# A change to a kernel

A Trainium2 kernel in raw Bass. Each change is traced through the code before it is run; then its result is given, and at the end why.

## The inputs

The reference program's inputs, by name, type and shape:

~~~text
x: float32 [4, 1024, 256]
ctx_1024: float32 [4, 77, 256]
L0_xattn_Wq: float32 [256, 256]
L0_xattn_bq: float32 [256]
L0_xattn_Wk: float32 [256, 256]
L0_xattn_bk: float32 [256]
L0_xattn_Wv: float32 [256, 256]
L0_xattn_bv: float32 [256]
L0_xattn_Wo: float32 [256, 256]
L0_xattn_bo: float32 [256]
L0_ffn_Wg: float32 [256, 8]
L0_ffn_W1: float32 [8, 256, 1024]
L0_ffn_b1: float32 [8, 1024]
L0_ffn_W2: float32 [8, 1024, 256]
L0_ffn_b2: float32 [8, 256]
~~~

## The kernel

This version passes the check below. Parts that the changes do not touch are left out, as marked.

~~~python
from contextlib import ExitStack
import concourse.bass as bass
from concourse import mybir
from concourse.alu_op_type import AluOpType as ALU
F32 = mybir.dt.float32
F32R = mybir.dt.float32r
BF16 = mybir.dt.bfloat16
I32 = mybir.dt.int32
U32 = mybir.dt.uint32
ACT = mybir.ActivationFunctionType
AX_X = mybir.AxisListType.X
P = 128
B, L, D = 4, 1024, 256
S, H = 77, 16
HD = D // H
SCALE = HD ** -0.5
EPS = 1e-5
E, HID, TOPK = 8, 1024, 2
NTOK = B * L
CAP = -(-NTOK * TOPK * 105 // (E * 100))
CH = 512
NCH = NTOK // CH
SUB = CH // P
KC = D // P
GH = 4
NG = H // GH
GROWS = GH * S
TL = [104, 102, 102]
TO = [0, 104, 206]
TW = max(TL)
NT = NG * len(TL)
TT = 120
XC = 3 * TT
NX = -(-CAP // XC)
ROW = D + 1 + E
BIG = 100000.0
KROWS = 3 * 2 * HD + H
T_Q, T_NEGMAX = 1, 8
T_MAX = (3, 3, 4, 4, 5, 6, 7, 7)
T_SPREAD, T_WO, T_X2T, T_LOGITS, T_EX, T_POS = 2, 3, 8, 9, 10, 11
def segments():
    out = []
    for hl in range(GH):
        for j in range(len(TL)):
            lo, hi = max(hl * S, TO[j]), min((hl + 1) * S, TO[j] + TL[j])
            if lo < hi:
                out.append((hl, j, lo - TO[j], lo - hl * S, hi - lo))
    return out
C_ID = 0
C_TRI = C_ID + P
C_SEL = C_TRI + P
C_BLK = C_SEL + 2 * P
C_ON = C_BLK + 8 * S
C_OH = C_ON + 3 * P
C_IO = C_OH + NT * TW
C_EB = C_IO + TOPK * SUB * E
C_START = C_EB + SUB * E
C_N = C_START + E
def constants(np):
# ... lines 60 to 73 left out
    c[:, C_IO:C_IO + TOPK * SUB * E] = np.tile(np.arange(E), TOPK * SUB)
    c[:, C_EB:C_EB + SUB * E] = np.tile(np.arange(E) * CAP + CAP, SUB)
# ... lines 76 to 78 left out
COUNTS = """xn_stats xn_mv xn_ve xn_rs xn_ready xt_psum xt_ready q_psum q_hi q_lo max_psum max_read negmax
    nmt_psum nmt_ready sc_psum p_ready pv_tile ou_ready dt_ready rd_ready rb_psum ot_ready wo_psum
    xr_bias x1_ready x1_stored x2_stats x2_mv x2_ve x2_rs x2_ready tok_ready x2t_psum x2t_ready lg_psum
    top_ready idx_ready idf_ready dif_ready ex_ready den_ready gate0 gate1 oh_ready gw_ready gate_row
    bothb_ready chosen carry_ready carryb_ready pos_psum over place pk_ready destf_ready dest_ready
    tok_row x_loaded xr_loaded kbm_loaded k_loaded0 k_loaded1 v_loaded0 v_loaded1 pool_set""".split()
EXPERT_COUNTS = """w_high w_split b1_loaded xt_psum xt_high xt_low h_psum h_high h_full h_low l2_done
    y_psum b2g_ready y_ready""".split()
def prime(eng, semaphores):
    for one in semaphores:
        eng.sem_inc(one, 1)
def after(count, primed=1):
    return (max(count, 0) if isinstance(count, int) else count) + primed
def scatter(pool, whole, slots, u, c):
    i, r = c // TOPK, c % TOPK
    pool.indirect_dma_start(
        slots[:, :], bass.IndirectOffsetOnAxis(ap=whole["dest"][:].bitcast(U32)[:, u, r, i:i + 1], axis=0),
        whole["row"][:, u, i, :], None, bounds_check=E * CAP - 1, oob_is_err=False).then_inc(whole["s_scat"][u], 16)
def build(nc, x, ctxT, watt, wg, bcols, brows, w1, b1, w2, b2, cst, out):
    slots = nc.dram_tensor("slots", (E * CAP, ROW), F32, kind="Internal").ap()
    with ExitStack() as top:
        sb = lambda name, shape, dt: top.enter_context(nc.sbuf_tensor(name, shape, dt))
        sem = lambda name: top.enter_context(nc.semaphore(name))
        whole = dict(
            cc=sb("cc", [P, C_N], F32), row=sb("row", [P, 2, SUB, ROW], F32), dest=sb("dest", [P, 2, TOPK, SUB], I32),
            w1raw=sb("w1raw", [P, KC, HID], F32), w2raw=sb("w2raw", [P, HID // P, D], F32), s_init=sem("s_init"), s_scat=[sem(f"s_scat{u}") for u in range(2)],
            s={n: sem("s_" + n) for n in COUNTS}, q_stacked=[sem(f"s_q_stacked{u}") for u in range(2)],
            e={n: sem("e_" + n) for n in EXPERT_COUNTS}, s_w=sem("e_weights"),
            x_in=[sem(f"e_x_in{i}") for i in range(NX)], added=[sem(f"e_added{i}") for i in range(NX)])
        passed = {n: sem("passed_" + n) for n in ("act", "dve", "pool")}
        banks = [top.enter_context(nc.psum_tensor(f"bank{i}", [P, 512], F32)) for i in range(8)]
        with ExitStack() as att:
            attention_and_routing(nc, att, whole, passed, banks, slots, x, ctxT, watt, wg, bcols, brows, w1, w2, cst, out)
        with ExitStack() as ffn:
            experts(nc, ffn, whole, passed, banks, slots, w1, b1, w2, b2, out)
def attention_and_routing(nc, ctx, whole, passed, banks, slots, x, ctxT, watt, wg, bcols, brows, w1, w2, cst, out):
    sb = lambda name, shape, dt: ctx.enter_context(nc.sbuf_tensor(name, shape, dt))
    sem = lambda name: ctx.enter_context(nc.semaphore(name))
    cc, s_init, s_scat = whole["cc"], whole["s_init"], whole["s_scat"]
    s, q_stacked = whole["s"], whole["q_stacked"]
    ident = cc[:, C_ID:C_ID + P]
    wq = sb("wq", [P, KC, D], F32)
# ... lines 121 to 126 left out
    kst = sb("kst", [KROWS, NT, TW], F32R)
    vst = sb("vst", [TW, NT, P], F32)
    vf = sb("vf", [S, B, D], F32)
    fill = sb("fill", [P, ROW], F32)
    k_tiles = nc.dram_tensor("k_tiles", (B, P, NT, TW), F32, kind="Internal").ap()
    k_diag = nc.dram_tensor("k_diag", (B, P, 2 * 8 * S), F32, kind="Internal").ap()
    kbm = sb("kbm", [P, 2, 8 * S], F32R)
# ... lines 134 to 151 left out
    NP = 4
    pr = sb("pr", [TW, NP, CH], F32)
    ou = sb("ou", [P, 2, CH], F32)
    dt = sb("dt", [P, CH], F32)
    row, dest = whole["row"], whole["dest"]
    top8 = sb("top8", [P, SUB, 8], F32)
    idx8 = sb("idx8", [P, SUB, 8], U32)
    idf = sb("idf", [P, TOPK, SUB], F32)
# ... lines 160 to 164 left out
    gw = sb("gw", [P, TOPK, SUB, E], F32)
# ... lines 166 to 173 left out
    tok = sb("tok", [P, SUB], I32)
    with ExitStack() as pre:
        psb = lambda name, shape, dt: pre.enter_context(nc.sbuf_tensor(name, shape, dt))
# ... lines 177 to 181 left out
        kl = psb("kl", [P, 2, B * S], F32R)
        kbh = psb("kbh", [P, B, 2, 8 * S], F32R)
        kbl = psb("kbl", [P, B, 2, 8 * S], F32R)
    c_names = """tables ctx wk ident cst wq rest small k v kf kh kl vf fill kbh kbl hot ones_set k_first k_first_low v_first
        diag kept kept_low""".split()
    cs = {n: sem("c_" + n) for n in c_names}
    with ExitStack() as start:
        block = start.enter_context(nc.Block())
        counts = [*s.values(), *q_stacked, *whole["e"].values(), whole["s_w"], *whole["x_in"]]
        @block.sync
        def _(sp):
            sp.dma_start(cx[:], ctxT).then_inc(cs["ctx"], 16)
            sp.dma_start(cc[:, 0:P], cst[:, 0:P]).then_inc(cs["ident"], 16)
        @block.scalar
        def _(act):
            act.dma_start(wkv[:], watt[:, 0:2]).then_inc(cs["wk"], 16)
            act.dma_start(bc[:], bcols).then_inc(cs["wk"], 16)
            act.dma_start(bv_row[:], brows[0:1, :].to_broadcast([P, D])).then_inc(cs["wk"], 16)
            prime(act, counts[4::5])
            act.wait_ge(cs["fill"], 2)
            act.activation(ex[:], half[:], ACT.Exp).then_inc(cs["tables"], 1)
        @block.tensor
        def _(pe):
            prime(pe, counts[0::5] + counts[1::5])
        @block.vector
        def _(dve):
            prime(dve, counts[2::5] + counts[3::5])
        @block.gpsimd
        def _(pool):
            pool.memset(fill[:], 0.0).then_inc(cs["fill"], 1)
            pool.memset(half[:], -0.5).then_inc(cs["fill"], 1)
            pool.wait_ge(cs["fill"], 2)
            pool.memset(fill[:].bitcast(I32)[:, D:D + 1], int(BIG)).then_inc(cs["fill"], 1)
    xr = sb("xr", [P, SUB, D], F32)
    rd = sb("rd", [P, CH], F32)
    ot = sb("ot", [P, 2, CH], F32)
    x1 = sb("x1", [P, SUB, D], F32)
    x2t = sb("x2t", [P, KC, CH], F32)
    QS = 16 * 19
    xv = x.rearrange("(c i p) d -> c p i d", i=SUB, p=P)
    ov = out.rearrange("(c i p) d -> c p i d", i=SUB, p=P)
    SC, PV = banks[4:6], banks[6:8]
    SLOT_ROWS = E * CAP // P
    FILLS = 6
    assert SLOT_ROWS * P * TOPK >= 0
    def steps(eng, step):
        for k in (-2, -1, 0):
            step(eng, k, k % 2, k // 2, True, k >= -1, k >= 0, False)
        with eng.Fori(0, NCH // 2 - 2) as b:
            step(eng, 2 * b + 1, 1, b, True, True, True, True)
            step(eng, 2 * b + 2, 0, b + 1, True, True, True, True)
        for k in range(NCH - 3, NCH + 1):
            step(eng, k, k % 2, k // 2, k < NCH - 2, k < NCH - 1, k < NCH, True)
    def bcast(ap, shape):
        return ap.to_broadcast(shape)
    with ExitStack() as main:
        block = main.enter_context(nc.Block())
        blk = cc[:, C_BLK:C_BLK + 616].rearrange("p (h s) -> p h s", h=8)
        def diagonal(eng, dst, src, b, m, ready):
            eng.tensor_tensor(dst[:, b, m, :].rearrange("p (h s) -> p h s", h=8),
                              src[:, m, b * S:b * S + S].rearrange("p (a s) -> p a s", a=1).to_broadcast([P, 8, S]),
                              blk, ALU.mult).then_inc(ready, 1)
        def first_keys(eng, r, part, loaded):
            for m in range(2):
                for t in range(3):
                    p0, lo = 64 * m + HD * t, GROWS * m + TO[t]
                    eng.dma_start(kst[r:r + 32, 3 * m + t:NT:6, 0:TL[t]].bitcast(F32),
                                  part[p0:p0 + 32, 0, :, lo:lo + TL[t]].bitcast(F32)).then_inc(loaded, 16)
        def keep_keys(eng, r, part, kept):
            for m in range(2):
                for t in range(3):
                    p0, lo = 64 * m + HD * t, GROWS * m + TO[t]
                    for half_ in range(2):
                        eng.dma_start(k_tiles[1:B, r:r + 32, 3 * m + t + 6 * half_, 0:TL[t]].rearrange("b r c -> r b c"),
                                      part[p0:p0 + 32, 1:B, half_, lo:lo + TL[t]].bitcast(F32)).then_inc(kept, 16)
        def values(eng, n, half_, loaded):
            t0, g0 = 6 * half_, 2 * half_
            for hl, t, p0, s0, rows in segments():
                src = vf[s0:s0 + rows, bass.ds(n, 1), 64 * g0:64 * g0 + 128].rearrange("p a (g w) -> p (a g) w", g=2)
                eng.dma_start(vst[p0:p0 + rows, t0 + t:t0 + 6:3, HD * hl:HD * hl + HD],
                              src[:, :, HD * hl:HD * hl + HD]).then_inc(loaded, 16)
        def sync_context(sp):
            sp.dma_start(wq[:], watt[:, 2]).then_inc(cs["wq"], 16)
            sp.dma_start(cc[:, P:C_N], cst[:, P:C_N]).then_inc(cs["cst"], 16)
            for dst, src in ((wo[:], watt[:, 3]), (wgs[:], wg), (bo_row[:], brows[1:2, :].to_broadcast([P, D]))):
                sp.dma_start(dst, src).then_inc(cs["rest"], 16)
            sp.wait_ge(cs["kbh"], 2)
            sp.dma_start(kbm[:].bitcast(F32), kbh[:, 0].bitcast(F32)).then_inc(s["kbm_loaded"], 16)
            for r in (0, 64):
                first_keys(sp, r, kbh, cs["k_first"])
        def pe_context(pe):
            pe.wait_ge(cs["ctx"], 16)
            pe.wait_ge(cs["wk"], 48)
            for m in range(2):
                for kc in range(KC):
                    mm = pe.matmul(banks[m][:, 0:B * S], wkv[:, 0, kc, P * m:P * m + P], cx[:, kc, :],
                                   start=(kc == 0), stop=(kc == KC - 1))
                mm.then_inc(cs["k"], 1)
        def pe_context_values(pe):
            for b in range(B):
                for kc in range(KC):
                    mm = pe.matmul(banks[4 + b][0:S, 0:D], cx[:, kc, b * S:b * S + S], wkv[:, 1, kc, :],
                                   start=(kc == 0), stop=(kc == KC - 1))
                mm.then_inc(cs["v"], 1)
        def act_context(act):
            act.wait_ge(cs["cst"], 16)
            act.activation(kst[96:112, :, :], cc[96:112, C_OH:C_OH + NT * TW].rearrange("p (t w) -> p t w", t=NT),
                           ACT.Copy).then_inc(cs["hot"], 1)
            for g in range(NG):
                act.activation(vst[:, 3 * g:3 * g + 3, :],
                               cc[0:TW, C_ON:C_ON + 3 * P].rearrange("p (j w) -> p j w", j=3), ACT.Copy)\
                   .then_inc(cs["ones_set"], 1)
            act.activation(tri[:], cc[:, C_TRI:C_TRI + P], ACT.Copy).then_inc(cs["small"], 1)
        def dve_context(dve):
# ... lines 296 to 301 left out
                dve.tensor_tensor(kl[:, m, :], kf[:, m, :], kh[:, m, :], ALU.subtract).then_inc(cs["kl"], 1)
# ... lines 303 to 305 left out
            for b in range(B):
                dve.wait_ge(cs["v"], b + 1)
                dve.tensor_tensor(vf[:, b, :], banks[4 + b][0:S, 0:D], bv_row[0:S, :], ALU.add).then_inc(cs["vf"], 1)
        def dve_context_rest(dve):
            for b in range(1, B):
                for m in range(2):
                    diagonal(dve, kbh, kh, b, m, cs["kbh"])
            dve.memset(ones[:], 1.0).then_inc(cs["small"], 1)
            dve.tensor_copy(carry[:], cc[:, C_START:C_START + E]).then_inc(s["carry_ready"], 1)
            dve.wait_ge(s["carry_ready"], after(1))
            dve.tensor_copy(carryb[:], carry[:]).then_inc(s["carryb_ready"], 1)
        def pool_context(pool):
            pool.wait_ge(cs["fill"], 3)
            done = E * CAP // P * P
            for i, (lo, hi) in enumerate(((done, done + 1), (done + 1, E * CAP))):
                pool.dma_start(slots[lo:hi, :], fill[0:hi - lo, :]).then_inc(s_scat[i], 16)
            pool.wait_ge(cs["cst"], 16)
            pool.wait_ge(cs["kl"], 2)
            for m in range(2):
                diagonal(pool, kbl, kl, 0, m, cs["kbl"])
            pool.wait_ge(cs["kbl"], 2)
            first_keys(pool, 32, kbl, cs["k_first_low"])
            pool.wait_ge(cs["vf"], B)
            pool.wait_ge(cs["ones_set"], NG)
            values(pool, 0, 0, cs["v_first"])
            pool.iota(tok[:], pattern=[[P, SUB]], base=0, channel_multiplier=1).then_inc(s["tok_ready"], 1)
            pool.memset(row[:, 1], 0.0).then_inc(s["pool_set"], 1)
            pool.memset(dest[:, 1], int(BIG)).then_inc(s["pool_set"], 1)
        def sync_step(sp, k, u, n, ln_on, a_on, b_on, f_on):
            a, j, v = k + 1, k - 1, 1 - u
            if f_on:
                sp.wait_ge(s["x1_ready"], after(SUB * j))
                sp.dma_start(xr[:], xv[j]).then_inc(s["xr_loaded"], 16)
            if ln_on:
                sp.wait_ge(s["xn_ready"], after(SUB * (a + 1)))
                sp.dma_start(xt[:], xv[a + 1]).then_inc(s["x_loaded"], 16)
            if ln_on and not a_on:
                sync_context(sp)
            if a_on and b_on and u == 1:
                sp.wait_ge(cs["diag"], 16)
                sp.wait_ge(s["max_psum"], after(SUB * NG * a))
                sp.dma_start(kbm[:].bitcast(F32).rearrange("p m c -> p (m c)"), k_diag[n + 1])\
                  .then_inc(s["kbm_loaded"], 16)
            if b_on and f_on and u == 0:
                stationary(sp, k, n, 1)
            if a_on:
                sp.wait_ge(s["q_lo"], after(2 * (a + 1)))
                sp.wait_ge(s["sc_psum"], after(NT * k))
                for m in range(2):
                    for t in range(3):
                        p0, place_ = 64 * m + HD * t, 2 * (3 * m + t)
                        for r, src in ((0, qh), (32, qh), (64, ql)):
                            sp.dma_start(qs[r:r + 32, v, place_:place_ + 2, :].bitcast(F32),
                                         src[p0:p0 + 32].bitcast(F32)).then_inc(q_stacked[v], 16)
            if f_on:
                sp.wait_ge(s["x1_ready"], after(SUB * (j + 1)))
                sp.dma_start(ov[j], x1[:]).then_inc(s["x1_stored"], 16)
            if a_on:
                sp.wait_ge(s["nmt_ready"], after(a + 1))
                sp.dma_start(qs[96:112, v, :, :].bitcast(F32),
                             bcast(nmt[:].bitcast(F32).rearrange("h (a c) -> h a c", a=1), [H, NT, CH])).then_inc(q_stacked[v], 16)
            if a_on and u == 1:
                if b_on:
                    stationary(sp, a, n + 1, 0)
                else:
                    sp.wait_ge(cs["vf"], B)
                    sp.wait_ge(cs["ones_set"], NG)
                    values(sp, 0, 1, s["v_loaded1"])
                    sp.wait_ge(cs["kbh"], 2 * B)
                    sp.dma_start(k_diag[1:B].rearrange("b p c -> p b c"),
                                 kbh[:, 1:B].bitcast(F32).rearrange("p b m c -> p b (m c)")).then_inc(cs["diag"], 16)
                    for r in (0, 64):
                        keep_keys(sp, r, kbh, cs["kept"])
            if a_on and not f_on:
                for part in range(FILLS * (k + 1) // 2, FILLS * (k + 2) // 2):
                    lo, hi = SLOT_ROWS * part // FILLS, SLOT_ROWS * (part + 1) // FILLS
                    sp.dma_start(slots[lo * P:hi * P, :].rearrange("(n p) r -> p n r", p=P),
                                 bcast(fill[:].rearrange("p (a r) -> p a r", a=1), [P, hi - lo, ROW])).then_inc(s_init, 16)
        def stationary(sp, c, n, half):
            t0 = 6 * half
            sp.wait_ge(cs["kept"], 16 * 24)
            sp.wait_ge(cs["kept_low"], 16 * 12)
            sp.wait_ge(s["sc_psum"], after(NT * (c - 1) + t0 + 6))
            for t in range(3):
                sp.dma_start(kst[0:96, t0 + t:t0 + 6:3, 0:TL[t]].bitcast(F32),
                             k_tiles[n, 0:96, t0 + t:t0 + 6:3, 0:TL[t]]).then_inc(s[f"k_loaded{half}"], 16)
            sp.wait_ge(s["pv_tile"], after(NT * (c - 1) + t0 + 6))
            values(sp, n, half, s[f"v_loaded{half}"])
        @block.sync
        def _(sp):
            steps(sp, sync_step)
            sp.dma_start(whole["w1raw"][:], w1[0]).then_inc(whole["s_w"], 16)
            sp.dma_start(whole["w2raw"][:], w2[0]).then_inc(whole["s_w"], 16)
            sp.wait_ge(s["x1_stored"], after(16 * NCH))
# ... lines 400 to 412 left out
        def pe_values(pe, k, n, t, first):
            g, w = t // 3, TL[t % 3]
            if t % 3 == 0:
                pe.wait_ge(s["ou_ready"], after(NG * k + g - 1))
            if first and t == 0:
                pe.wait_ge(cs["v_first"], 16 * 6)
            if t in (0, 6):
                pe.wait_ge(s[f"v_loaded{t // 6}"], after(16 * 6 * (n + t // 6)))
            pe.wait_ge(s["p_ready"], after(NT * k + t + 1))
            pe.matmul(PV[g % 2][:], vst[0:w, t, :], pr[0:w, t % NP, :], start=(t % 3 == 0), stop=(t % 3 == 2))\
              .then_inc(s["pv_tile"], 1)
        def pe_maxima(pe, a, ba, pair):
            for c in (2 * pair, 2 * pair + 1):
                i, g = c // NG, c % NG
                if c == 0:
                    pe.wait_ge(s["kbm_loaded"], after(16 * (ba + 1)))
                if c < 2:
                    pe.wait_ge(s["q_lo"], after(2 * (a + 1)))
                else:
                    pe.wait_ge(s["max_read"], after(SUB * NG * a + c - 1))
                pe.matmul(banks[2 + c % 2][:, 0:GROWS], qh[:, g // 2, P * i:P * i + P],
                          kbm[:, g // 2, GROWS * (g % 2):GROWS * (g % 2) + GROWS],
                          start=True, stop=True).then_inc(s["max_psum"], 1)
# ... lines 436 to 516 left out
        def _(pe):
            pe_context(pe)
            steps(pe, pe_step)
        def act_group(act, k, g):
            act.wait_ge(s["pv_tile"], after(NT * k + 3 * g + 3))
            act.wait_ge(s["rd_ready"], after(k))
            act.activation(dt[32 * g:32 * g + 32, :], PV[g % 2][64:96, :], ACT.Copy).then_inc(s["dt_ready"], 1)
            act.wait_ge(s["ot_ready"], after(2 * k))
            act.activation(ou[64 * (g % 2):64 * (g % 2) + 64, g // 2, :], PV[g % 2][0:64, :], ACT.Copy)\
               .then_inc(s["ou_ready"], 1)
# ... lines 527 to 565 left out
        def _(act):
            steps(act, act_step)
        def statistics(dve, src, c, stats, name, tiles):
            for i in tiles:
                if name == "x2":
                    dve.wait_ge(s["x1_ready"], after(SUB * c + i + 1))
                dve.wait_ge(s[name + "_mv"], after(SUB * c))
                dve.bn_stats(stats[:, i, :], src[:, i, :]).then_inc(s[name + "_stats"], 1)
        def aggregate(dve, c, stats, moments, name):
            dve.wait_ge(s[name + "_ready"], after(SUB * c))
            dve.wait_ge(s[name + "_stats"], after(SUB * (c + 1)))
            dve.sem_inc(passed["dve"], 1)
            for i in range(SUB):
                dve.bn_aggr(moments[:, i, :], stats[:, i, :]).then_inc(s[name + "_mv"], 1)
        def maxima(dve, a, pair):
            for c in (2 * pair, 2 * pair + 1):
                i, g = c // NG, c % NG
                dve.wait_ge(s["max_psum"], after(SUB * NG * a + c + 1))
                dve.tensor_reduce(mx[:, i, GH * g:GH * g + GH],
                                  banks[2 + c % 2][:, 0:GROWS].rearrange("p (h s) -> p h s", h=GH),
                                  AX_X, ALU.max).then_inc(s["max_read"], 1)
        def dve_step(dve, k, u, n, ln_on, a_on, b_on, f_on):
# ... lines 588 to 624 left out
            if a_on:
# ... lines 626 to 628 left out
                dve.wait_ge(s["nmt_psum"], after(a))
                dve.tensor_scalar(nm[:], mx[:], -1.0, None, ALU.mult).then_inc(s["negmax"], 1)
            if f_on:
                dve.wait_ge(s["x2_rs"], after(j + 1))
                dve.wait_ge(s_scat[v], after(16 * SUB * TOPK * n, 16))
                for i in range(SUB):
                    dve.tensor_scalar(row[:, v, i, 0:D], x1[:, i, :], mv2[:, i, 0:1], rs2[:, i:i + 1],
                                      ALU.subtract, ALU.mult).then_inc(s["x2_ready"], 1)
                dve.wait_ge(s["tok_ready"], after(j + 1))
                dve.tensor_copy(row[:].bitcast(I32)[:, v, :, D], tok[:]).then_inc(s["tok_row"], 1)
            if ln_on:
                dve.wait_ge(s["x_loaded"], after(16 * (a + 2)))
                statistics(dve, xt, a + 1, st, "xn", range(SUB))
                aggregate(dve, a + 1, st, mv, "xn")
            if f_on:
                dve.wait_ge(s["tok_row"], after(j + 1))
                dve.tensor_scalar(tok[:], tok[:], CH, None, ALU.add).then_inc(s["tok_ready"], 1)
                choose(dve, j)
            if ln_on:
# ... lines 648 to 687 left out
        def route(dve, j, v):
# ... lines 689 to 711 left out
            dve.tensor_tensor(over[:], ranks, cc[:, C_EB:C_EB + 32].rearrange("p (i e) -> p i e", e=E),
                              ALU.is_ge).then_inc(s["over"], 1)
            dve.wait_ge(s["gw_ready"], after(j + 1))
            dve.tensor_tensor(row[:, v, :, D + 1:ROW], gw[:, 0], gw[:, 1], ALU.add).then_inc(s["gate_row"], 1)
            dve.wait_ge(s["over"], after(j + 1))
            dve.wait_ge(s["pk_ready"], after(j))
            dve.scalar_tensor_tensor(out=place[:], in0=over[:], scalar=BIG, in1=ranks, op0=ALU.mult, op1=ALU.add)\
# ... lines 719 to 731 left out
        def _(dve):
            steps(dve, dve_step)
        def pool_step(pool, k, u, n, ln_on, a_on, b_on, f_on):
            a, j = k + 1, k - 1
            if f_on:
                pool.wait_ge(s["xr_loaded"], after(16 * (j + 1)))
                pool.tensor_tensor(xr[:], xr[:], bcast(bo_row[:].rearrange("p (a d) -> p a d", a=1), [P, SUB, D]),
                                   ALU.add).then_inc(s["xr_bias"], 1)
                pool.wait_ge(s_init, 16 * FILLS)
                pool.wait_ge(s["pool_set"], after(2))
                pool.wait_ge(s["tok_row"], after(j))
                pool.wait_ge(s["gate_row"], after(j))
                pool.wait_ge(s["dest_ready"], after(j))
                pool.sem_inc(passed["pool"], 1)
                for c in range(SUB * TOPK):
                    scatter(pool, whole, slots, u, c)
                variance_root(pool, j, mv2, ve2, rs2, "x2")
            if ln_on:
                variance_root(pool, a + 1, mv, ve, rs, "xn")
                if not a_on:
                    pool_context(pool)
                elif not b_on:
                    for b in range(1, B):
                        for m in range(2):
                            diagonal(pool, kbl, kl, b, m, cs["kbl"])
                    pool.wait_ge(cs["kbl"], 2 * B)
                    keep_keys(pool, 32, kbl, cs["kept_low"])
        def variance_root(pool, c, moments, plus, root, name):
            pool.wait_ge(s[name + "_rs"], after(c))
            pool.wait_ge(s[name + "_mv"], after(SUB * (c + 1)))
            pool.sem_inc(passed["pool"], 1)
            pool.tensor_scalar(plus[:], moments[:, :, 1], EPS, None, ALU.add).then_inc(s[name + "_ve"], 1)
            pool.wait_ge(s[name + "_ve"], after(c + 1))
            pool.wait_ge(s[name + "_ready"], after(SUB * c))
            pool.tensor_tensor(root[:], plus[:], half[:], ALU.pow).then_inc(s[name + "_rs"], 1)
        @block.gpsimd
        def _(pool):
            steps(pool, pool_step)
def experts(nc, ctx, whole, passed, banks, slots, w1, b1, w2, b2, out):
    sb = lambda name, shape, dt: ctx.enter_context(nc.sbuf_tensor(name, shape, dt))
    ident = whole["cc"][:, C_ID:C_ID + P]
    w1raw, w2raw = whole["w1raw"], whole["w2raw"]
    MT = HID // P
    sizes = [[min(TT, CAP - XC * c - TT * t) for t in range(3)] for c in range(NX)]
    STEPS = NX * MT
# ... lines 777 to 780 left out
    w2l = [sb(f"w2l{i}", [P, MT, D], F32R) for i in range(2)]
    b1s = sb("b1s", [P, E, MT], F32)
    b2r = sb("b2r", [TT, E, D], F32)
    xin = [sb(f"xin{i}", [TT, 3, ROW], F32) for i in range(NX)]
    xh = sb("xh", [P, 2, KC, XC], F32R)
    xl = sb("xl", [P, 2, KC, XC], F32R)
    NH = 4
# ... lines 788 to 790 left out
    b2g = sb("b2g", [TT, 2, 3, D], F32)
    ys = sb("ys", [TT, 2, 3, D], F32)
    XT, HB, YB = banks[0:2], [banks[2], banks[3], banks[7]], banks[4:7]
    s, x_in, added, s_w = whole["e"], whole["x_in"], whole["added"], whole["s_w"]
    block = ctx.enter_context(nc.Block())
    def pairs(eng, turn):
        with eng.Fori(0, E // 2 - 1) as b:
            turn(eng, b, False)
        turn(eng, E // 2 - 1, True)
    def chunks(b, last):
        for eo in range(2):
            for c in range(NX):
                e = 2 * b + eo
                yield e, eo, c, NX * e + c, not (last and eo == 1 and c == NX - 1)
    def gate_of(e, c, t, z):
        return xin[c][0:z, t, bass.ds(D + 1 + e, 1)]
    def sync_pair(sp, b, last):
        for e, eo, c, q, _ in chunks(b, last):
            sp.wait_ge(added[c], after(48 * e, 16))
            lo, two, z = e * CAP + XC * c, 2 * TT, sizes[c][2]
            front = slots[bass.ds(lo, two), :].rearrange("(t p) r -> p t r", p=TT)
            sp.dma_start(xin[c][:, 0:2, :], front).then_inc(x_in[c], 16)
            sp.dma_start(xin[c][0:z, 2, :], slots[bass.ds(lo + two, z), :]).then_inc(x_in[c], 16)
            if c == 0 and not (last and eo == 1):
                sp.wait_ge(s["w_split"], after(2 * (e + 1)))
                sp.dma_start(w1raw[:], w1[e + 1]).then_inc(s_w, 16)
                sp.dma_start(w2raw[:], w2[e + 1]).then_inc(s_w, 16)
    @block.sync
    def _(sp):
        sp.dma_start(b1s[:], b1).then_inc(s["b1_loaded"], 16)
        for u in range(2):
            sp.wait_ge(whole["s_scat"][u], after(16 * SUB * TOPK * (NCH // 2 + u), 16))
        pairs(sp, sync_pair)
    def transpose_x(pe, e, c, q):
        pe.wait_ge(x_in[c], after(32 * (e + 1)))
        for kc in range(KC):
            for t, z in enumerate(sizes[c]):
                mm = pe.transpose(XT[kc][:, TT * t:TT * t + z], xin[c][0:z, t, P * kc:P * kc + P], ident[0:z, 0:z])
            mm.then_inc(s["xt_psum"], 1)
    def layer1(pe, e, eo, c, q, m):
        n, at, g = sum(sizes[c]), MT * c + m, STEPS * e + MT * c + m
        o = HB[at % 3][:, 0:n]
# ... lines 833 to 861 left out
        for e, eo, c, q, follows in chunks(b, last):
# ... lines 863 to 870 left out
        for one in behind:
            layer2(pe, *one)
    @block.tensor
    def _(pe):
        transpose_x(pe, 0, 0, 0)
        pairs(pe, pe_pair)
    def round_x(act, c, q, x0):
        n = sum(sizes[c])
        act.wait_ge(s["h_psum"], after(MT * (q - 1)))
        for kc in range(KC):
            act.wait_ge(s["xt_psum"], after(KC * q + kc + 1))
            act.activation(xh[:, x0, kc, 0:n], XT[kc][:, 0:n], ACT.Copy).then_inc(s["xt_high"], 1)
    def act_pair(act, b, last):
        for e, eo, c, q, follows in chunks(b, last):
# ... lines 885 to 896 left out
    def _(act):
        act.wait_ge(s["b1_loaded"], after(16))
        round_x(act, 0, 0, 0)
        pairs(act, act_pair)
    def split_weights(dve, e, eo, part):
        raw, high, low = ((w1raw, w1h, w1l), (w2raw, w2h, w2l))[part // 2]
        if part % 2 == 0:
            dve.wait_ge(s_w, after(32 * (e + 1)))
            dve.wait_ge(s["l2_done"], after(STEPS * (e - 1)))
            dve.tensor_copy(high[eo][:], raw[:]).then_inc(s["w_high"], 1)
        else:
            dve.wait_ge(s["w_high"], after(2 * e + part // 2 + 1))
            dve.tensor_tensor(low[eo][:], raw[:], high[eo][:], ALU.subtract).then_inc(s["w_split"], 1)
    def rest_x(dve, c, q, x0):
        n = sum(sizes[c])
        for kc in range(KC):
            dve.wait_ge(s["xt_high"], after(KC * q + kc + 1))
            dve.tensor_tensor(xl[:, x0, kc, 0:n], XT[kc][:, 0:n], xh[:, x0, kc, 0:n], ALU.subtract)\
               .then_inc(s["xt_low"], 1)
    def outputs(dve, e, eo, c, q):
        y0 = (NX * eo + c) % 2
        dve.wait_ge(s["l2_done"], after(MT * (q + 1)))
        dve.wait_ge(s["b2g_ready"], after(3 * (q + 1)))
        if c >= 2:
            dve.wait_ge(added[c - 2], after(48 * (e + 1), 16))
        else:
            dve.wait_ge(added[c + 1], after(48 * e, 16))
        for t, z in enumerate(sizes[c]):
            dve.scalar_tensor_tensor(out=ys[0:z, y0, t, :], in0=YB[t][0:z, 0:D], scalar=gate_of(e, c, t, z),
                                     in1=b2g[0:z, y0, t, :], op0=ALU.mult, op1=ALU.add).then_inc(s["y_ready"], 1)
    def dve_pair(dve, b, last):
        behind = None
        for e, eo, c, q, follows in chunks(b, last):
# ... lines 930 to 944 left out
    def _(dve):
        for part in range(4):
            split_weights(dve, 0, 0, part)
        rest_x(dve, 0, 0, 0)
        pairs(dve, dve_pair)
    def pool_pair(pool, b, last):
        for e, eo, c, q, _ in chunks(b, last):
            y0 = (NX * eo + c) % 2
            pool.wait_ge(s["y_ready"], after(3 * q))
            pool.wait_ge(x_in[c], after(32 * (e + 1)))
            pool.sem_inc(passed["pool"], 1)
            for t, z in enumerate(sizes[c]):
                pool.tensor_tensor(b2g[0:z, y0, t, :], b2r[0:z, e, :], gate_of(e, c, t, z).to_broadcast([z, D]),
                                   ALU.mult).then_inc(s["b2g_ready"], 1)
            for t, z in enumerate(sizes[c]):
                if t == 0 and c == 0:
                    for before in range(NX):
                        pool.wait_ge(added[before], after(48 * e, 16))
                pool.wait_ge(s["y_ready"], after(3 * q + t + 1))
                pool.sem_inc(passed["pool"], 1)
                pool.indirect_dma_start(
                    out[:, :], bass.IndirectOffsetOnAxis(ap=xin[c][0:z, t, D:D + 1].bitcast(U32), axis=0),
                    ys[0:z, y0, t, :], None, bounds_check=NTOK - 1, oob_is_err=False,
                    compute_op=ALU.add).then_inc(added[c], 16)
    @block.gpsimd
    def _(pool):
        for c in range(SUB * TOPK):
            scatter(pool, whole, slots, (NCH - 1) % 2, c)
        part = TT // NX
        for c in range(NX):
            pool.dma_start(b2r[part * c:part * c + part], b2[:, :].rearrange("(a e) d -> a e d", a=1)
                           .to_broadcast([part, E, D])).then_inc(added[c], 16)
        for c in range(NX):
            pool.wait_ge(added[c], 16)
        pairs(pool, pool_pair)
        for c in range(NX):
            pool.wait_ge(added[c], after(48 * E, 16))
def kernel(**inputs):
    import numpy as np
# ... lines 984 to 987 left out
    rows = lambda w: w.reshape(-1, P, w.shape[-1]).transpose(1, 0, 2)
# ... lines 989 to 1004 left out
    aps = {k: nc.dram_tensor(k, v.shape, F32, kind="ExternalInput").ap() for k, v in arrays.items()}
    out = nc.dram_tensor("out", (NTOK, D), F32, kind="ExternalOutput").ap()
# ... lines 1007 to 1010 left out
~~~

## The check

Each version is built for the chip and then run in the instruction-level simulator with its race detector on. The run must end, and the outputs must be finite and agree with the reference within bounds. A version can fail by a data race, a semaphore race, a deadlock, NaN or inf, wrong values, a read of memory that it has not written, or a refusal by the build. The simulator fills memory that was never written with NaN and refuses most reads of bytes that still belong to an earlier tile.

## Change 1, to the kernel above

~~~diff
--- before.py
+++ after.py
@@ -32,7 +32,7 @@
 TT = 120
 XC = 3 * TT
 NX = -(-CAP // XC)
-ROW = D + 1 + E
+ROW = D + E
 BIG = 100000.0
 KROWS = 3 * 2 * HD + H
 T_Q, T_NEGMAX = 1, 8
@@ -82,39 +82,41 @@
     top_ready idx_ready idf_ready dif_ready ex_ready den_ready gate0 gate1 oh_ready gw_ready gate_row
     bothb_ready chosen carry_ready carryb_ready pos_psum over place pk_ready destf_ready dest_ready
     tok_row x_loaded xr_loaded kbm_loaded k_loaded0 k_loaded1 v_loaded0 v_loaded1 pool_set""".split()
-EXPERT_COUNTS = """w_high w_split b1_loaded xt_psum xt_high xt_low h_psum h_high h_full h_low l2_done
+EXPERT_COUNTS = """w_high w_split b1_loaded xt_psum xt_high xt_low h_psum h_high h_full h_low x_clear l2_done
     y_psum b2g_ready y_ready""".split()
 def prime(eng, semaphores):
     for one in semaphores:
         eng.sem_inc(one, 1)
 def after(count, primed=1):
     return (max(count, 0) if isinstance(count, int) else count) + primed
-def scatter(pool, whole, slots, u, c):
+def scatter(pool, whole, slot_token, u, c):
     i, r = c // TOPK, c % TOPK
     pool.indirect_dma_start(
-        slots[:, :], bass.IndirectOffsetOnAxis(ap=whole["dest"][:].bitcast(U32)[:, u, r, i:i + 1], axis=0),
-        whole["row"][:, u, i, :], None, bounds_check=E * CAP - 1, oob_is_err=False).then_inc(whole["s_scat"][u], 16)
+        slot_token[:, :], bass.IndirectOffsetOnAxis(ap=whole["dest"][:].bitcast(U32)[:, u, r, i:i + 1], axis=0),
+        whole["number"][:, u, i:i + 1], None, bounds_check=E * CAP - 1, oob_is_err=False).then_inc(whole["s_scat"][u], 16)
 def build(nc, x, ctxT, watt, wg, bcols, brows, w1, b1, w2, b2, cst, out):
-    slots = nc.dram_tensor("slots", (E * CAP, ROW), F32, kind="Internal").ap()
+    slot_token = nc.dram_tensor("slot_token", (E * CAP, 1), I32, kind="Internal").ap()
+    rows = nc.dram_tensor("rows", (NTOK, ROW), F32, kind="Internal").ap()
     with ExitStack() as top:
         sb = lambda name, shape, dt: top.enter_context(nc.sbuf_tensor(name, shape, dt))
         sem = lambda name: top.enter_context(nc.semaphore(name))
         whole = dict(
-            cc=sb("cc", [P, C_N], F32), row=sb("row", [P, 2, SUB, ROW], F32), dest=sb("dest", [P, 2, TOPK, SUB], I32),
-            w1raw=sb("w1raw", [P, KC, HID], F32), w2raw=sb("w2raw", [P, HID // P, D], F32), s_init=sem("s_init"), s_scat=[sem(f"s_scat{u}") for u in range(2)],
+            cc=sb("cc", [P, C_N], F32), number=sb("number", [P, 2, SUB], I32), dest=sb("dest", [P, 2, TOPK, SUB], I32),
+            w1raw=sb("w1raw", [P, KC, HID], F32), w2raw=sb("w2raw", [P, HID // P, D], F32), row_stored=[sem(f"s_row_stored{u}") for u in range(2)], s_scat=[sem(f"s_scat{u}") for u in range(2)],
             s={n: sem("s_" + n) for n in COUNTS}, q_stacked=[sem(f"s_q_stacked{u}") for u in range(2)],
             e={n: sem("e_" + n) for n in EXPERT_COUNTS}, s_w=sem("e_weights"),
-            x_in=[sem(f"e_x_in{i}") for i in range(NX)], added=[sem(f"e_added{i}") for i in range(NX)])
+            x_in=[sem(f"e_x_in{i}") for i in range(NX)],
+            tok_in=[sem(f"e_tok_in{i}") for i in range(NX)], added=[sem(f"e_added{i}") for i in range(NX)])
         passed = {n: sem("passed_" + n) for n in ("act", "dve", "pool")}
         banks = [top.enter_context(nc.psum_tensor(f"bank{i}", [P, 512], F32)) for i in range(8)]
         with ExitStack() as att:
-            attention_and_routing(nc, att, whole, passed, banks, slots, x, ctxT, watt, wg, bcols, brows, w1, w2, cst, out)
+            attention_and_routing(nc, att, whole, passed, banks, slot_token, rows, x, ctxT, watt, wg, bcols, brows, w1, w2, cst, out)
         with ExitStack() as ffn:
-            experts(nc, ffn, whole, passed, banks, slots, w1, b1, w2, b2, out)
-def attention_and_routing(nc, ctx, whole, passed, banks, slots, x, ctxT, watt, wg, bcols, brows, w1, w2, cst, out):
+            experts(nc, ffn, whole, passed, banks, slot_token, rows, w1, b1, w2, b2, out)
+def attention_and_routing(nc, ctx, whole, passed, banks, slot_token, rows, x, ctxT, watt, wg, bcols, brows, w1, w2, cst, out):
     sb = lambda name, shape, dt: ctx.enter_context(nc.sbuf_tensor(name, shape, dt))
     sem = lambda name: ctx.enter_context(nc.semaphore(name))
-    cc, s_init, s_scat = whole["cc"], whole["s_init"], whole["s_scat"]
+    cc, s_scat, row_stored = whole["cc"], whole["s_scat"], whole["row_stored"]
     s, q_stacked = whole["s"], whole["q_stacked"]
     ident = cc[:, C_ID:C_ID + P]
     wq = sb("wq", [P, KC, D], F32)
@@ -127,7 +129,7 @@
     kst = sb("kst", [KROWS, NT, TW], F32R)
     vst = sb("vst", [TW, NT, P], F32)
     vf = sb("vf", [S, B, D], F32)
-    fill = sb("fill", [P, ROW], F32)
+    nobody = sb("nobody", [32, E * CAP // 32], I32)
     k_tiles = nc.dram_tensor("k_tiles", (B, P, NT, TW), F32, kind="Internal").ap()
     k_diag = nc.dram_tensor("k_diag", (B, P, 2 * 8 * S), F32, kind="Internal").ap()
     kbm = sb("kbm", [P, 2, 8 * S], F32R)
@@ -153,7 +155,8 @@
     pr = sb("pr", [TW, NP, CH], F32)
     ou = sb("ou", [P, 2, CH], F32)
     dt = sb("dt", [P, CH], F32)
-    row, dest = whole["row"], whole["dest"]
+    row = sb("row", [P, 2, SUB, ROW], F32)
+    dest, number = whole["dest"], whole["number"]
     top8 = sb("top8", [P, SUB, 8], F32)
     idx8 = sb("idx8", [P, SUB, 8], U32)
     idf = sb("idf", [P, TOPK, SUB], F32)
@@ -187,7 +190,7 @@
     cs = {n: sem("c_" + n) for n in c_names}
     with ExitStack() as start:
         block = start.enter_context(nc.Block())
-        counts = [*s.values(), *q_stacked, *whole["e"].values(), whole["s_w"], *whole["x_in"]]
+        counts = [*s.values(), *q_stacked, *whole["e"].values(), whole["s_w"], *whole["tok_in"], *row_stored]
         @block.sync
         def _(sp):
             sp.dma_start(cx[:], ctxT).then_inc(cs["ctx"], 16)
@@ -208,10 +211,8 @@
             prime(dve, counts[2::5] + counts[3::5])
         @block.gpsimd
         def _(pool):
-            pool.memset(fill[:], 0.0).then_inc(cs["fill"], 1)
+            pool.memset(nobody[:], int(BIG)).then_inc(cs["fill"], 1)
             pool.memset(half[:], -0.5).then_inc(cs["fill"], 1)
-            pool.wait_ge(cs["fill"], 2)
-            pool.memset(fill[:].bitcast(I32)[:, D:D + 1], int(BIG)).then_inc(cs["fill"], 1)
     xr = sb("xr", [P, SUB, D], F32)
     rd = sb("rd", [P, CH], F32)
     ot = sb("ot", [P, 2, CH], F32)
@@ -220,10 +221,8 @@
     QS = 16 * 19
     xv = x.rearrange("(c i p) d -> c p i d", i=SUB, p=P)
     ov = out.rearrange("(c i p) d -> c p i d", i=SUB, p=P)
+    rv = rows.rearrange("(c i p) d -> c p i d", i=SUB, p=P)
     SC, PV = banks[4:6], banks[6:8]
-    SLOT_ROWS = E * CAP // P
-    FILLS = 6
-    assert SLOT_ROWS * P * TOPK >= 0
     def steps(eng, step):
         for k in (-2, -1, 0):
             step(eng, k, k % 2, k // 2, True, k >= -1, k >= 0, False)
@@ -310,15 +309,18 @@
             for b in range(1, B):
                 for m in range(2):
                     diagonal(dve, kbh, kh, b, m, cs["kbh"])
+            for b in range(1, B):
+                for m in range(2):
+                    diagonal(dve, kbl, kl, b, m, cs["kbl"])
             dve.memset(ones[:], 1.0).then_inc(cs["small"], 1)
             dve.tensor_copy(carry[:], cc[:, C_START:C_START + E]).then_inc(s["carry_ready"], 1)
             dve.wait_ge(s["carry_ready"], after(1))
             dve.tensor_copy(carryb[:], carry[:]).then_inc(s["carryb_ready"], 1)
         def pool_context(pool):
-            pool.wait_ge(cs["fill"], 3)
-            done = E * CAP // P * P
-            for i, (lo, hi) in enumerate(((done, done + 1), (done + 1, E * CAP))):
-                pool.dma_start(slots[lo:hi, :], fill[0:hi - lo, :]).then_inc(s_scat[i], 16)
+            pool.wait_ge(cs["fill"], 2)
+            table = slot_token.rearrange("(p n) o -> p (n o)", p=32)
+            for i in range(2):
+                pool.dma_start(table[16 * i:16 * i + 16], nobody[16 * i:16 * i + 16]).then_inc(s_scat[i], 16)
             pool.wait_ge(cs["cst"], 16)
             pool.wait_ge(cs["kl"], 2)
             for m in range(2):
@@ -329,7 +331,7 @@
             pool.wait_ge(cs["ones_set"], NG)
             values(pool, 0, 0, cs["v_first"])
             pool.iota(tok[:], pattern=[[P, SUB]], base=0, channel_multiplier=1).then_inc(s["tok_ready"], 1)
-            pool.memset(row[:, 1], 0.0).then_inc(s["pool_set"], 1)
+            pool.memset(number[:, 1], 0).then_inc(s["pool_set"], 1)
             pool.memset(dest[:, 1], int(BIG)).then_inc(s["pool_set"], 1)
         def sync_step(sp, k, u, n, ln_on, a_on, b_on, f_on):
             a, j, v = k + 1, k - 1, 1 - u
@@ -342,7 +344,7 @@
             if ln_on and not a_on:
                 sync_context(sp)
             if a_on and b_on and u == 1:
-                sp.wait_ge(cs["diag"], 16)
+                sp.wait_ge(cs["diag"], 16 * (B - 1))
                 sp.wait_ge(s["max_psum"], after(SUB * NG * a))
                 sp.dma_start(kbm[:].bitcast(F32).rearrange("p m c -> p (m c)"), k_diag[n + 1])\
                   .then_inc(s["kbm_loaded"], 16)
@@ -372,15 +374,15 @@
                     sp.wait_ge(cs["ones_set"], NG)
                     values(sp, 0, 1, s["v_loaded1"])
                     sp.wait_ge(cs["kbh"], 2 * B)
-                    sp.dma_start(k_diag[1:B].rearrange("b p c -> p b c"),
-                                 kbh[:, 1:B].bitcast(F32).rearrange("p b m c -> p b (m c)")).then_inc(cs["diag"], 16)
-                    for r in (0, 64):
-                        keep_keys(sp, r, kbh, cs["kept"])
-            if a_on and not f_on:
-                for part in range(FILLS * (k + 1) // 2, FILLS * (k + 2) // 2):
-                    lo, hi = SLOT_ROWS * part // FILLS, SLOT_ROWS * (part + 1) // FILLS
-                    sp.dma_start(slots[lo * P:hi * P, :].rearrange("(n p) r -> p n r", p=P),
-                                 bcast(fill[:].rearrange("p (a r) -> p a r", a=1), [P, hi - lo, ROW])).then_inc(s_init, 16)
+                    sp.dma_start(k_diag[1].rearrange("p (m c) -> p m c", m=2), kbh[:, 1].bitcast(F32)).then_inc(cs["diag"], 16)
+                    keep_keys(sp, 0, kbh, cs["kept"])
+            if b_on and not f_on:
+                for b in range(2, B):
+                    sp.dma_start(k_diag[b].rearrange("p (m c) -> p m c", m=2), kbh[:, b].bitcast(F32)).then_inc(cs["diag"], 16)
+                keep_keys(sp, 64, kbh, cs["kept"])
+            if f_on:
+                sp.wait_ge(s["gate_row"], after(j + 1))
+                sp.dma_start(rv[j], row[:, v]).then_inc(row_stored[v], 16)
         def stationary(sp, c, n, half):
             t0 = 6 * half
             sp.wait_ge(cs["kept"], 16 * 24)
@@ -631,11 +633,12 @@
             if f_on:
                 dve.wait_ge(s["x2_rs"], after(j + 1))
                 dve.wait_ge(s_scat[v], after(16 * SUB * TOPK * n, 16))
+                dve.wait_ge(row_stored[v], after(16 * (n - 1) if u == 0 else 16 * n))
                 for i in range(SUB):
                     dve.tensor_scalar(row[:, v, i, 0:D], x1[:, i, :], mv2[:, i, 0:1], rs2[:, i:i + 1],
                                       ALU.subtract, ALU.mult).then_inc(s["x2_ready"], 1)
                 dve.wait_ge(s["tok_ready"], after(j + 1))
-                dve.tensor_copy(row[:].bitcast(I32)[:, v, :, D], tok[:]).then_inc(s["tok_row"], 1)
+                dve.tensor_copy(number[:, v], tok[:]).then_inc(s["tok_row"], 1)
             if ln_on:
                 dve.wait_ge(s["x_loaded"], after(16 * (a + 2)))
                 statistics(dve, xt, a + 1, st, "xn", range(SUB))
@@ -712,7 +715,7 @@
             dve.tensor_tensor(over[:], ranks, cc[:, C_EB:C_EB + 32].rearrange("p (i e) -> p i e", e=E),
                               ALU.is_ge).then_inc(s["over"], 1)
             dve.wait_ge(s["gw_ready"], after(j + 1))
-            dve.tensor_tensor(row[:, v, :, D + 1:ROW], gw[:, 0], gw[:, 1], ALU.add).then_inc(s["gate_row"], 1)
+            dve.tensor_tensor(row[:, v, :, D:ROW], gw[:, 0], gw[:, 1], ALU.add).then_inc(s["gate_row"], 1)
             dve.wait_ge(s["over"], after(j + 1))
             dve.wait_ge(s["pk_ready"], after(j))
             dve.scalar_tensor_tensor(out=place[:], in0=over[:], scalar=BIG, in1=ranks, op0=ALU.mult, op1=ALU.add)\
@@ -737,23 +740,20 @@
                 pool.wait_ge(s["xr_loaded"], after(16 * (j + 1)))
                 pool.tensor_tensor(xr[:], xr[:], bcast(bo_row[:].rearrange("p (a d) -> p a d", a=1), [P, SUB, D]),
                                    ALU.add).then_inc(s["xr_bias"], 1)
-                pool.wait_ge(s_init, 16 * FILLS)
+                pool.wait_ge(s_scat[0], 16)
+                pool.wait_ge(s_scat[1], 16)
                 pool.wait_ge(s["pool_set"], after(2))
                 pool.wait_ge(s["tok_row"], after(j))
-                pool.wait_ge(s["gate_row"], after(j))
                 pool.wait_ge(s["dest_ready"], after(j))
                 pool.sem_inc(passed["pool"], 1)
                 for c in range(SUB * TOPK):
-                    scatter(pool, whole, slots, u, c)
+                    scatter(pool, whole, slot_token, u, c)
                 variance_root(pool, j, mv2, ve2, rs2, "x2")
             if ln_on:
                 variance_root(pool, a + 1, mv, ve, rs, "xn")
                 if not a_on:
                     pool_context(pool)
                 elif not b_on:
-                    for b in range(1, B):
-                        for m in range(2):
-                            diagonal(pool, kbl, kl, b, m, cs["kbl"])
                     pool.wait_ge(cs["kbl"], 2 * B)
                     keep_keys(pool, 32, kbl, cs["kept_low"])
         def variance_root(pool, c, moments, plus, root, name):
@@ -767,7 +767,7 @@
         @block.gpsimd
         def _(pool):
             steps(pool, pool_step)
-def experts(nc, ctx, whole, passed, banks, slots, w1, b1, w2, b2, out):
+def experts(nc, ctx, whole, passed, banks, slot_token, rows, w1, b1, w2, b2, out):
     sb = lambda name, shape, dt: ctx.enter_context(nc.sbuf_tensor(name, shape, dt))
     ident = whole["cc"][:, C_ID:C_ID + P]
     w1raw, w2raw = whole["w1raw"], whole["w2raw"]
@@ -781,6 +781,7 @@
     w2l = [sb(f"w2l{i}", [P, MT, D], F32R) for i in range(2)]
     b1s = sb("b1s", [P, E, MT], F32)
     b2r = sb("b2r", [TT, E, D], F32)
+    tkn = [sb(f"tkn{i}", [TT, 3], I32) for i in range(NX)]
     xin = [sb(f"xin{i}", [TT, 3, ROW], F32) for i in range(NX)]
     xh = sb("xh", [P, 2, KC, XC], F32R)
     xl = sb("xl", [P, 2, KC, XC], F32R)
@@ -791,7 +792,7 @@
     b2g = sb("b2g", [TT, 2, 3, D], F32)
     ys = sb("ys", [TT, 2, 3, D], F32)
     XT, HB, YB = banks[0:2], [banks[2], banks[3], banks[7]], banks[4:7]
-    s, x_in, added, s_w = whole["e"], whole["x_in"], whole["added"], whole["s_w"]
+    s, x_in, tok_in, added, s_w = whole["e"], whole["x_in"], whole["tok_in"], whole["added"], whole["s_w"]
     block = ctx.enter_context(nc.Block())
     def pairs(eng, turn):
         with eng.Fori(0, E // 2 - 1) as b:
@@ -803,14 +804,14 @@
                 e = 2 * b + eo
                 yield e, eo, c, NX * e + c, not (last and eo == 1 and c == NX - 1)
     def gate_of(e, c, t, z):
-        return xin[c][0:z, t, bass.ds(D + 1 + e, 1)]
+        return xin[c][0:z, t, bass.ds(D + e, 1)]
     def sync_pair(sp, b, last):
         for e, eo, c, q, _ in chunks(b, last):
             sp.wait_ge(added[c], after(48 * e, 16))
             lo, two, z = e * CAP + XC * c, 2 * TT, sizes[c][2]
-            front = slots[bass.ds(lo, two), :].rearrange("(t p) r -> p t r", p=TT)
-            sp.dma_start(xin[c][:, 0:2, :], front).then_inc(x_in[c], 16)
-            sp.dma_start(xin[c][0:z, 2, :], slots[bass.ds(lo + two, z), :]).then_inc(x_in[c], 16)
+            sp.dma_start(tkn[c][:, 0:2], slot_token[bass.ds(lo, two), :].rearrange("(t p) o -> p (t o)", p=TT),
+                         allow_slow_non_contiguous=True).then_inc(tok_in[c], 16)
+            sp.dma_start(tkn[c][0:z, 2:3], slot_token[bass.ds(lo + two, z), :]).then_inc(tok_in[c], 16)
             if c == 0 and not (last and eo == 1):
                 sp.wait_ge(s["w_split"], after(2 * (e + 1)))
                 sp.dma_start(w1raw[:], w1[e + 1]).then_inc(s_w, 16)
@@ -820,9 +821,10 @@
         sp.dma_start(b1s[:], b1).then_inc(s["b1_loaded"], 16)
         for u in range(2):
             sp.wait_ge(whole["s_scat"][u], after(16 * SUB * TOPK * (NCH // 2 + u), 16))
+            sp.wait_ge(whole["row_stored"][u], after(16 * NCH // 2))
         pairs(sp, sync_pair)
     def transpose_x(pe, e, c, q):
-        pe.wait_ge(x_in[c], after(32 * (e + 1)))
+        pe.wait_ge(x_in[c], 48 * (e + 1))
         for kc in range(KC):
             for t, z in enumerate(sizes[c]):
                 mm = pe.transpose(XT[kc][:, TT * t:TT * t + z], xin[c][0:z, t, P * kc:P * kc + P], ident[0:z, 0:z])
@@ -947,11 +949,21 @@
             split_weights(dve, 0, 0, part)
         rest_x(dve, 0, 0, 0)
         pairs(dve, dve_pair)
+    def gather(pool, e, c):
+        pool.wait_ge(tok_in[c], after(32 * (e + 1)))
+        pool.sem_inc(passed["pool"], 1)
+        for t, z in enumerate(sizes[c]):
+            pool.indirect_dma_start(
+                xin[c][0:z, t, :], None, rows[:, :],
+                bass.IndirectOffsetOnAxis(ap=tkn[c][0:z, t:t + 1].bitcast(U32), axis=0),
+                bounds_check=NTOK - 1, oob_is_err=False).then_inc(x_in[c], 16)
     def pool_pair(pool, b, last):
         for e, eo, c, q, _ in chunks(b, last):
+            if not (last and eo == 1 and c > NX - 3):
+                gather(pool, e + (c + 2) // NX, (c + 2) % NX)
             y0 = (NX * eo + c) % 2
             pool.wait_ge(s["y_ready"], after(3 * q))
-            pool.wait_ge(x_in[c], after(32 * (e + 1)))
+            pool.wait_ge(x_in[c], 48 * (e + 1))
             pool.sem_inc(passed["pool"], 1)
             for t, z in enumerate(sizes[c]):
                 pool.tensor_tensor(b2g[0:z, y0, t, :], b2r[0:z, e, :], gate_of(e, c, t, z).to_broadcast([z, D]),
@@ -963,13 +975,18 @@
                 pool.wait_ge(s["y_ready"], after(3 * q + t + 1))
                 pool.sem_inc(passed["pool"], 1)
                 pool.indirect_dma_start(
-                    out[:, :], bass.IndirectOffsetOnAxis(ap=xin[c][0:z, t, D:D + 1].bitcast(U32), axis=0),
+                    out[:, :], bass.IndirectOffsetOnAxis(ap=tkn[c][0:z, t:t + 1].bitcast(U32), axis=0),
                     ys[0:z, y0, t, :], None, bounds_check=NTOK - 1, oob_is_err=False,
                     compute_op=ALU.add).then_inc(added[c], 16)
     @block.gpsimd
     def _(pool):
         for c in range(SUB * TOPK):
-            scatter(pool, whole, slots, (NCH - 1) % 2, c)
+            scatter(pool, whole, slot_token, (NCH - 1) % 2, c)
+        for one in xin:
+            pool.memset(one[:], 0.0).then_inc(s["x_clear"], 1)
+        pool.wait_ge(s["x_clear"], after(NX))
+        for c in range(2):
+            gather(pool, 0, c)
         part = TT // NX
         for c in range(NX):
             pool.dma_start(b2r[part * c:part * c + part], b2[:, :].rearrange("(a e) d -> a e d", a=1)
~~~

### Trace

1. The hunks in order.
- `ROW` falls from 265 to 264, because the token column leaves the row.
- `x_clear` joins `EXPERT_COUNTS`. `scatter` now writes `slot_token` from `number`.
- `build` gains DRAM `slot_token` [8608,1] and `rows` [4096,264], SBUF `number`, and semaphores `row_stored` and `tok_in`. `s_init` goes.
- `fill` becomes `nobody` [32,269]. `row` moves from `whole` into the attention scope.
- `counts` drops `x_in` and gains `tok_in` and `row_stored`. The start block memsets `nobody`.
- `rv` is added; `SLOT_ROWS` and `FILLS` go.
- The `kbl` diagonals for b = 1..3 move from Pool to `dve_context_rest`.
- `pool_context` fills `slot_token` with two DMAs on `s_scat`.
- `sync_step` splits the `k_diag` and `kept` stores over k = -1 and 0, and stores `row` to `rows`.
- DVE waits on `row_stored` and writes `number`. The gates move to `D:ROW`.
- Pool's scatter waits change.
- In experts, SP loads `tkn` with `tok_in`. Pool gathers `xin` from `rows` with `x_in`. The `xin` memsets and two gathers stand before the `b2r` loads.

2. Sizes. CAP is ceil(8192*105/800) = 1076, so E*CAP = 8608 = 32*269 and the view of `slot_token` divides exactly. The two fills take partitions 0-15 and 16-31 and cover all rows. NX = 3, and the sizes are 120,120,120 / 120,120,120 / 120,120,116. Each chunk gets three gathers, 48 in total, which `48 * (e + 1)` on the unprimed `x_in` matches.

3. Does the row buffer get reused too early? At k=1 (u=1, v=0, n=0) DVE waits for 0+1, which the prime gives. At k=2 (v=1, n=1) it waits for 16*0+1, the first use of that half. At k=3 (v=0, n=1) it waits for 17, the store of chunk 0. At k=8 (v=1, n=4) it waits for 49, the stores of chunks 1, 3 and 5. The final `after(16 * NCH // 2)` is 65, from four stores per half. These counts agree.

4. Does `row_stored` cover all of `row`? SP waits `gate_row` for j+1. The gate write comes later on DVE than the x2 writes, in a queue that the Trainium skill (the PSUM page) describes as strict FIFO, and its gates are derived from the x2 data. `route` is partly left out, so its place in the step is not traced.

5. Scatter side. Pool at k=1 waits `s_scat[0]` and `s_scat[1]` for 16, and only the fills can supply those. `dest[:, 1]` is 100000, so its scatters are dropped. `s_scat[0]` ends at 16+128*4 and `s_scat[1]` at 16+128*5, the latter including the eight scatters in experts. SP's final waits equal those totals.

6. `k_diag` and `kept`. At k=-1 one `diag` DMA and 12 `kept` DMAs are issued; at k=0, two and 12 more. At k=1 the waits are 48 and 16*24. Both are complete counts.

7. `kbl` now has two incrementing engines. Pool waits `cs["kbl"]` for 2 after its own two diagonals, and DVE adds six. Could DVE's increments meet that wait? It depends on where `dve_context_rest` is called. A call after the normalisation of chunk 1 would follow Pool's second `variance_root`, which stands after `pool_context`; an earlier call would not. The call is left out, so this stays open.

8. `row` is now freed before its last store is awaited: the wait is in the experts' SP stream. Which experts tile lies over it depends on unseen allocations. The known attention tiles in front (`qs`, `[KROWS, 2, NT, CH]` by its uses, alone takes 49152 bytes) put `row` well above the early-written weights and `xin`, so the overlap would fall on later tiles. No finding can be closed from the printed lines.

9. Experts start, SP. It issues `b1s`, passes the scatter and row waits, then enters `sync_pair` with b=0, e=0, c=0. The first line is `sp.wait_ge(added[c], after(48 * e, 16))`, so `added[0]` must reach 16. Only then does SP issue the two `tkn[0]` loads, each with `.then_inc(tok_in[c], 16)`.

10. Experts start, Pool. Eight scatters are issued. Three memsets bring `x_clear` from its prime of 1 to 4, which meets `after(NX)` = 4. Then `gather(pool, 0, 0)` opens with `pool.wait_ge(tok_in[c], after(32 * (e + 1)))`, which is `tok_in[0]` >= 33. After the two gathers come the `b2r` DMAs with `.then_inc(added[c], 16)`.

11. Who can raise `added[0]` to 16 before that? The printed increments are the `b2r` loads and the accumulating scatters in `pool_pair`. Both follow the gather on Pool.
Could it be primed? `counts` lists `s`, `q_stacked`, `e`, `s_w`, `tok_in` and `row_stored`; `added` is not there, and a prime would give only 1. The 16 in `after(48 * e, 16)` is exactly the `b2r` contribution.

12. Could `tok_in[0]` reach 33 otherwise? Its prime gives 1, and the remaining 32 come only from SP's two `tkn[0]` loads. Those stand behind the `added[0]` wait. So SP waits for Pool's `b2r` DMA, while Pool waits for SP's token loads.
The old code had no such cycle. There Pool issued `b2r` straight after the scatters, with no wait on SP in between.

13. Remaining places. In the steady state, the gather of (e+1,0) follows the adds of (e,0) on Pool, and the gather of (e+1,1) follows those of (e,1). The second expert of the last pair skips c=1 and c=2, so every `xin[c]` is gathered once per expert. The gather for (e+1,1) also sits behind SP's `w_split` wait, whose DVE side is left out. `xin` is zeroed before gathers that may skip token 100000, so no unwritten bytes would be read there.

14. Weighing. The cycle between `added[0]` >= 16 on SP and `tok_in[0]` >= 33 on Pool holds on every schedule and uses printed lines only. PE would stand at `x_in[0]` >= 48 behind it. The `kbl` wait shared by two engines is a possible earlier semaphore race, but its deciding call is unseen. The forecast is a hang at the start of the expert block.

Verdict before the run: it deadlocks (chance of passing: 3 in 100).

### Result

The version deadlocked.

~~~text
DeadlockException: Deadlock detected!
simulate(): machine quiescent with 21 timeline(s) still parked — deadlock:
  core 0 I-4488: parked on SemWait { wait: SyncWait { sync_type: semaphore, id: 188, ant_name: Some("e_x_in0"), wait_mode: sem_ge_imm, wait_value: Some(48), wait_reg: None }, receive_overhead_ns: 29 }
  core 0 I-6479: parked on SemWait { wait: SyncWait { sync_type: semaphore, id: 175, ant_name: Some("e_xt_psum"), wait_mode: sem_ge_imm, wait_value: Some(2), wait_reg: None }, receive_overhead_ns: 8 }
  core 0 I-7321: parked on SemWait { wait: SyncWait { sync_type: semaphore, id: 176, ant_name: Some("e_xt_high"), wait_mode: sem_ge_imm, wait_value: Some(2), wait_reg: None }, receive_overhead_ns: 7 }
[cut]
~~~

## Trying a fix

Steps 9 to 12 found this cycle. `e_x_in0` parked at 48 is the wait for the three gathers of `xin[0]`, which Pool never reaches; the other two printed lines, `e_xt_psum` and `e_xt_high` at 2, likely follow it. The message is cut afterwards.

~~~diff
--- before.py
+++ after.py
@@ -986,6 +986,4 @@
             pool.memset(one[:], 0.0).then_inc(s["x_clear"], 1)
         pool.wait_ge(s["x_clear"], after(NX))
-        for c in range(2):
-            gather(pool, 0, c)
         part = TT // NX
         for c in range(NX):
@@ -994,4 +992,6 @@
         for c in range(NX):
             pool.wait_ge(added[c], 16)
+        for c in range(2):
+            gather(pool, 0, c)
         pairs(pool, pool_pair)
         for c in range(NX):
~~~

Pool now issues the `b2r` loads first, so `added` reaches 16, SP loads `tkn`, and `tok_in` reaches 33 for the two gathers. No count or space changes. The main risk was hidden by the first hang: the gather of (e+1,1) stands before the bias products of (e,2) and behind SP's `w_split` wait, whose place on DVE is left out. A race in the first gathers is less likely. Chance of passing: 71 in 100.

The patched version passed the check.

The run confirms that issuing the `b2r` loads before the gathers ends the hang, and the `w_split` risk in the forecast did not show; the patched version was not run on a chip. The patch cures the cycle and keeps the whole change. Both first gathers now also wait for `added[2]`, which the cure does not need; putting them between the `b2r` loads and the `added` waits would avoid that (not run).

## Why change 1 failed

The rule comes from the code: an engine may not wait for another engine's work while that work waits for something the first engine issues later in its own program. The Trainium skill's page on debugging hangs lists an unsatisfiable set of semaphore waits as a usual cause. A chip would hang too (not run).

The trace in hindsight. The forecast was right, by the true cause; steps 9 to 12 decided it. The doubts of step 7 (`kbl` raised by Pool and DVE) and step 8 (`row` placed in the attention scope) rested on left-out lines. The patched version has the same `kbl` and `row` lines and passed, so the simulator objects to neither; that settles nothing about the chip. Step 4 left the place of `route` untraced, and step 13 the DVE side of `w_split`; the patched version leaves both as they were, and it passed.

To carry over. When a new wait is put in front of existing work of an engine, list which engines wait for that work, directly or through others, and whether one of them must get past its wait before the new wait can be met.
